# A change to a kernel

A Trainium2 kernel in raw Bass. Each change is traced through the code before it is run; then its result is given, and at the end why.

## The inputs

From the reference program:

~~~python
kernel_name = 'mk_flamingo_gated_d4_seqx_r4_73cd3e'
~~~

The reference program's inputs, by name, type and shape:

~~~text
x: float32 [16, 128, 256]
ctx_1024: float32 [16, 128, 256]
mask_BxSxS2_ik1: int32 [16, 128, 128]
g_xattn: float32 [4]
g_ffn: float32 [4]
L0_ffn_norm1_w: float32 [256]
L0_ffn_Wq: float32 [256, 256]
L0_ffn_Wk: float32 [256, 64]
L0_ffn_Wv: float32 [256, 64]
L0_ffn_Wo: float32 [256, 256]
L0_ffn_norm2_w: float32 [256]
L0_ffn_router_w: float32 [256, 8]
L0_ffn_router_b: float32 [8]
L0_ffn_W1: float32 [8, 256, 1024]
L0_ffn_b1: float32 [8, 1024]
L0_ffn_W2: float32 [8, 256, 1024]
L0_ffn_b2: float32 [8, 1024]
L0_ffn_W3: float32 [8, 1024, 256]
L0_ffn_b3: float32 [8, 256]
L1_xattn_Wq: float32 [256, 256]
L1_xattn_bq: float32 [256]
L1_xattn_Wk: float32 [256, 256]
L1_xattn_bk: float32 [256]
L1_xattn_Wv: float32 [256, 256]
L1_xattn_bv: float32 [256]
L1_xattn_Wo: float32 [256, 256]
L1_xattn_bo: float32 [256]
L1_ffn_sg_w: float32 [512, 256]
L1_ffn_su_w: float32 [512, 256]
L1_ffn_sd_w: float32 [256, 512]
L1_ffn_router_w: float32 [8, 256]
L1_ffn_routing_bias: float32 [8]
L1_ffn_wg: float32 [8, 512, 256]
L1_ffn_wu: float32 [8, 512, 256]
L1_ffn_wd: float32 [8, 256, 512]
L2_xattn_w_sim: float32 [768]
L2_xattn_b_sim: float32 [1]
L2_xattn_W_qv: float32 [1024, 256]
L2_xattn_b_qv: float32 [256]
L2_ffn_clip_x: float32 [1]
L2_ffn_clip_down: float32 [1]
L2_ffn_w_gate: float32 [704, 256]
L2_ffn_w_up: float32 [704, 256]
L2_ffn_w_down: float32 [256, 704]
L3_xattn_gamma: float32 [256]
L3_xattn_beta: float32 [256]
L3_ffn_Wg: float32 [4, 256]
L3_ffn_bg: float32 [4]
L3_ffn_Wi: float32 [1024, 256]
L3_ffn_Wo: float32 [256, 1024]
L3_ffn_A: float32 [4, 4, 256]
L3_ffn_B: float32 [4, 1024, 4]
~~~

## The kernel

This version passes the check below. Parts that the changes do not touch are left out, as marked.

~~~python
from contextlib import ExitStack
import numpy as np
import concourse.bass as bass
from concourse import mybir
ALU = mybir.AluOpType
ACT = mybir.ActivationFunctionType
AX = mybir.AxisListType.X
F32 = mybir.dt.float32
BF16 = mybir.dt.bfloat16
F32R = mybir.dt.float32r
I32 = mybir.dt.int32
U32 = mybir.dt.uint32
B, S, D = 16, 128, 256
P = 128
KD = D // P
T = B * S
# ... lines 17 to 23 left out
BANK = 512
NB = 8
ROUND = 12582912.0
SLOTS = 256
ROUTED = (2 * T + 8 * (SLOTS - 1)) // SLOTS
C_IDENT, C_DECAY, C_COS, C_SIN, C_CAUSAL, C_LESS, C_HEAD, C_IOTA, C_END = (
# ... lines 30 to 48 left out
    def __init__(self, eng, sem):
        self.eng, self.sem, self.n = eng, sem, 0
    def step(self, ins):
        ins.then_inc(self.sem, 1)
        self.n += 1
    def wait(self):
        self.eng.wait_ge(self.sem, self.n)
def build(nc, I, out):
    top = ExitStack()
    names = {}
    layer_sems = []
    def sb_in(ctx, name, shape, dt=F32):
        return ctx.enter_context(nc.sbuf_tensor(name, shape, dt))
    def sem(name):
        names[name] = names.get(name, 0) + 1
        assert names[name] == 1, name
        handle = nc.alloc_semaphore(name=name)
        layer_sems.append(handle)
        return handle
# ... lines 68 to 71 left out
    with top:
        X = sb_in(top, "X", [P, B, D])
        Z = sb_in(top, "Z", [P, B, D])
        CONST = sb_in(top, "CONST", [P, C_END])
        IDB = sb_in(top, "IDB", [P, P], BF16)
        GATES = sb_in(top, "GATES", [P, 8])
        STATS = sb_in(top, "STATS", [P, B, 6])
        MV = sb_in(top, "MV", [P, B, 2])
# ... lines 80 to 87 stand in the diff
            names["ZT"] = names.get("ZT", 0) + 1
            ZT = sb_in(ctx, f"ZT{names['ZT']}", [P, KD, T])
# ... lines 90 to 97 stand in the diff
        def stats(b, src):
            return nc.vector.bn_stats(STATS[:, b, :], src[:, b, :])
# ... lines 100 to 106 stand in the diff
                def _(sp):
                    for n in range(PARTS):
                        sp.dma_start(X[:, part(n), :], I["x"][part(n)].rearrange("b s d -> s b d")).then_inc(s_x[n], 16)
                    sp.dma_start(CONST[:, :], I["consts"]).then_inc(s_const, 16)
                    for i, g in enumerate(("g_xattn", "g_ffn")):
# ... lines 112 to 124 stand in the diff
                    nc.scalar.activation(GATES[:, :], GATES[:, :], ACT.Tanh).then_inc(s_gate, 1)
                @block.vector
                def _(dve):
                    for n in range(PARTS):
                        dve.wait_ge(s_x[n], 16)
                        for b in range(B)[part(n)]:
                            stats(b, X).then_inc(s_xs, 1)
# ... lines 132 to 155 left out
                def _(sp):
                    for dst, array in loads:
                        sp.dma_start(dst, array).then_inc(s_ld, 16)
                    if loads:
                        sp.wait_ge(s_ld, 16 * len(loads))
                @block.tensor
                def _(pe):
                    if turned:
                        for i in range(HB):
                            pe.wait_ge(s_zd, i + 1)
                            pe.wait_ge(s_za, i + 1)
                            turn_pair(i, Z, IDENT).then_inc(s_tr, 1)
# ... lines 168 to 251 left out
                def _(sp):
                    for tile, array in loads:
                        sp.dma_start(tile, array).then_inc(s_ld, 16)
                    if loads:
                        sp.wait_ge(s_ld, 16 * len(loads))
                @block.tensor
                def _(pe):
                    for i in range(pairs):
                        turn_pair(i, src, ident).then_inc(s_tr, 1)
                @block.vector
                def _(dve):
                    for i in range(0, pairs, 2):
                        dve.wait_ge(s_tr, i + 1)
                        nc.vector.tensor_copy(pair_target(dst, i), pair_bank(i, src.dtype)).then_inc(s_even, 1)
                @block.scalar
                def _(act):
                    for i in range(1, pairs, 2):
                        act.wait_ge(s_tr, i + 1)
                        nc.scalar.copy(pair_target(dst, i), pair_bank(i, src.dtype)).then_inc(s_odd, 1)
        def project(tag, W, sources, jobs_of, ones=None, loads=(), combine=None):
# ... lines 272 to 274 left out
            s_full, s_dve, s_act, s_one, s_ld = (
                sem(f"{tag}_{n}") for n in ("full", "emptied_dve", "emptied_act", "ones", "loaded"))
            emptied = lambda j: sum(jobs[i][1][4] == jobs[j][1][4] for i in range(j + 1))
            with nc.Block() as block:
                @block.sync
# ... lines 280 to 285 stand in the diff
                        pe.wait_ge(s_ld, 16 * len(loads))
                    for j, (n, (src, at, cols, r, eng, _)) in enumerate(jobs):
                        if j >= NB:
                            pe.wait_ge(s_dve if jobs[j - NB][1][4] == "dve" else s_act, emptied(j - NB))
# ... lines 290 to 310 left out
                def _(act):
                    run = empties(act, "act", s_act)
                    for n in range(BLOCKS):
                        run(n)
                @block.vector
                def _(dve):
# ... lines 317 to 323 left out
                    if combine is not None:
                        combine.end(dve)
                @block.gpsimd
# ... lines 327 to 334 stand in the diff
                if bias is None:
# ... lines 336 to 353 left out
                    def _(act):
                        act.wait_ge(s_ctx, 16)
                        for j in range(B // 2):
                            nc.scalar.activation(SQ[:, 2 * j:2 * j + 2, :], CTX[:, 2 * j:2 * j + 2, :],
                                                 ACT.Square).then_inc(s_sq, 1)
                    @block.tensor
                    def _(pe):
                        for j in range(B // 2):
                            pe.wait_ge(s_sq, j + 1)
                            nc.tensor.matmul(PS[:, j, :], CONST[:, C_DECAY:C_DECAY + P], SQ[:, 2 * j:2 * j + 2, :],
                                             start=True, stop=True).then_inc(s_r, 1)
# ... lines 365 to 382 left out
                    def _(pool):
                        for j in range(B // 2):
                            two = slice(2 * j, 2 * j + 2)
                            pool.wait_ge(s_t, j + 1)
                            nc.gpsimd.tensor_tensor(X[:, two, :], X[:, two, :], R[:, two, :], ALU.add).then_inc(s_x, 1)
# ... lines 388 to 511 left out
        def l0_attention():
            layernorm("l0a_ln", rms=True, have_stats=True)
            with ExitStack() as c:
                new_zt(c)
                AO = sb_in(c, "l0a_AO", [P, B, D])
                with ExitStack() as c2:
# ... lines 518 to 520 left out
                    with ExitStack() as c3:
                        W = sb_in(c3, "l0a_W", [P, KD, 2 * D + NG * DH])
                        XR = AO
                        with ExitStack() as c4:
# ... lines 525 to 527 left out
                            CS = sb_in(c4, "l0a_CS", [P, 4, P])
# ... lines 529 to 531 left out
                            with nc.Block() as block:
                                @block.sync
                                def _(sp):
                                    sp.dma_start(N1[:, :], I["norm1_rows"]).then_inc(s_n, 16)
                                    at = 0
                                    for w, n in (("L0_ffn_Wq", D), ("wk_rep", D), ("L0_ffn_Wv", NG * DH)):
                                        sp.dma_start(W[:, :, at:at + n],
                                                     I[w].rearrange("(k p) n -> p k n", p=P)).then_inc(s_w, 16)
# ... lines 540 to 546 stand in the diff
                                                         .rearrange("p b (i two) -> p b two i", two=2)[:, :, par, :])
                                table = lambda n: (CS[:, n, :].rearrange("p (o i) -> p o i", o=1)
# ... lines 549 to 596 left out
                                def _(pe):
                                    for i in range(B // 2):
                                        pe.wait_ge(s_xr, 2 * (i // (B // 4) + 1))
                                        turn_pair(i, XR, IDENT).then_inc(s_tr, 1)
# ... lines 601 to 630 left out
                def _(dve):
                    for j in range(B):
                        dve.wait_ge(s_full, j + 1)
                        empty(j, PS[:, j % NB, :]).then_inc(s_empty, 1)
                @block.scalar
                def _(act):
                    for j in range(B):
                        act.wait_ge(s_empty, j + 1)
                        if j >= 2:
                            act.wait_ge(s_then, j - 1)
                        then(j).then_inc(s_then, 1)
# ... lines 642 to 690 left out
                def _(pool):
                    pool.wait_ge(s_gb, 1)
                    for b in range(B):
                        nc.gpsimd.tensor_tensor(X[:, b, :], X[:, b, :], BIAS, ALU.add).then_inc(s_xb, 1)
# ... lines 695 to 709 left out
        def top_two(s_chain_name, c, dve, SRC, M8, IX, IXF, OH, experts):
# ... lines 711 to 718 left out
            iota = CONST[:, C_IOTA:C_IOTA + experts].rearrange("p (o e) -> p o e", o=1).broadcast_to([P, B, experts])
            for k in range(2):
                c.step(nc.vector.tensor_tensor(
# ... lines 722 to 728 stand in the diff
                M8 = sb_in(c, f"{tag}_M8", [P, B, 8])
                IX = sb_in(c, f"{tag}_IX", [P, B, 8], U32)
# ... lines 731 to 737 left out
                G = sb_in(c, f"{tag}_G", [P, 3, B])
                SL = sb_in(c, f"{tag}_SL", [P, 2, B, E8])
# ... lines 740 to 747 stand in the diff
                with nc.Block() as block:
                    @block.tensor
                    def _(pe):
# ... lines 751 to 754 left out
                        ins.then_inc(s_log, 1)
                        pe.wait_ge(s_sel, 1)
# ... lines 757 to 767 stand in the diff
                        if gating == "softmax":
# ... lines 769 to 774 stand in the diff
                        dve.wait_ge(s_log, 1)
# ... lines 776 to 854 left out
# ... lines 855 to 870 stand in the diff
# ... lines 871 to 874 left out
                self.s_up = [sem(f"{tag}_up_loaded{par}") for par in range(2)]
                self.s_down = [sem(f"{tag}_down_loaded{par}") for par in range(2)]
# ... lines 877 to 888 left out
            def first_tiles(self, sp):
                for j in range(2):
                    e = self.expert(sp, 0, j)
                    self.up(sp, e, j)
# ... lines 893 to 899 stand in the diff
            R = SLOTS // P
            RING = 4
            tiles = ROUTED
# ... lines 903 to 906 left out
            with ExitStack() as c:
# ... lines 908 to 912 left out
                CH = sb_in(c, f"{tag}_CH", [P, 2, KD, SLOTS], F32R)
                CL = sb_in(c, f"{tag}_CL", [P, 2, KD, SLOTS], F32R)
                SG = sb_in(c, f"{tag}_SG", [P, RING, SLOTS])
                HR = sb_in(c, f"{tag}_HR", [P, RING, SLOTS])
# ... lines 917 to 922 stand in the diff
                s_bias, s_row, s_store = ([sem(f"{tag}_{n}{par}") for par in range(2)]
                                          for n in ("down_bias", "rows_loaded", "stored"))
                (s_uh, s_ul, s_dh, s_dl, s_turn, s_ch, s_cl, s_up_done, s_silu, s_hr, s_hh, s_hl, s_y,
                 s_ycopy) = (sem(f"{tag}_{n}") for n in (
# ... lines 927 to 929 left out
# ... lines 930 to 937 stand in the diff
# ... lines 938 to 946 left out
                exists = lambda i, j: not isinstance(i, int) or 2 * i + j < tiles
                count = lambda i, j, f: NF * (2 * i + j) + f
                chunk_begun = lambda i, j, f, n: not isinstance(i, int) or count(i, j, f) >= n
                with nc.Block() as block:
# ... lines 951 to 961 stand in the diff
                                weights.up(sp, e, j)
# ... lines 963 to 970 left out
                        def down_bias(i, j):
                            e = weights.expert(sp, i, j)
                            if begun(i, j, 2):
                                sp.wait_ge(s_ycopy, 2 * i + j - 1)
# ... lines 975 to 977 left out
                        if bias:
                            down_bias(*LAST)
# ... lines 980 to 986 stand in the diff
                                for r in range(R):
                                    ins = nc.tensor.transpose(tb(j)[:, (k * R + r) * P:(k * R + r + 1) * P],
                                                              ROW[:, j % 2, r, k * P:(k + 1) * P], IDENT)
                            ins.then_inc(s_turn, 1)
# ... lines 991 to 1035 left out
                    def _(act):
# ... lines 1037 to 1065 left out
                            nc.scalar.copy(HH[:, j % 2, f, :], HR[:, f % RING, :]).then_inc(s_hh, 1)
# ... lines 1067 to 1076 stand in the diff
                                if chunk_begun(i, j, f, NF - 2):
                                    down_high(i, j - 1, f + 2)
                                if chunk_begun(i, j, f, 1):
                                    hidden_high(i, j, f - 1)
# ... lines 1081 to 1088 stand in the diff
                        turns(act, tile)
# ... lines 1090 to 1099 stand in the diff
                            j, f = j + f // NF, f % NF
                            if exists(i, j):
# ... lines 1102 to 1121 left out
                        def hidden_low(i, j, f):
                            j, f = j + f // NF, f % NF
                            dve.wait_ge(s_hh, count(i, j, f) + 1)
                            nc.vector.tensor_tensor(HL[:, j % 2, f, :], HR[:, f % RING, :],
                                                    HH[:, j % 2, f, :].bitcast(F32), ALU.subtract).then_inc(s_hl, 1)
                        def cols_low(i, j):
                            dve.wait_ge(s_ch, 2 * i + j + 1)
                            nc.vector.tensor_tensor(CL[:, j % 2, :, :], cols_v(tb(j)), CH[:, j % 2, :, :].bitcast(F32),
                                                    ALU.subtract).then_inc(s_cl, 1)
# ... lines 1131 to 1137 stand in the diff
                                ins = nc.vector.tensor_tensor(
                                    Y[:, j % 2, :, :], src,
# ... lines 1140 to 1142 left out
                            ins.then_inc(s_ycopy, 1)
# ... lines 1144 to 1158 left out
                        out_rows(*BEFORE_LAST)
# ... lines 1160 to 1196 stand in the diff
                        self.x_stats(dve, b - 1)
            def end(self, dve):
                self.x_stats(dve, B - 1)
# ... lines 1200 to 1206 stand in the diff
                                        (I["l0_b12"], I["l0_b3_rows"]))
                with ExitStack() as c2:
                    new_zt(c2)
                    XN = sb_in(c2, "l0m_XN", [P, B, D])
# ... lines 1211 to 1215 left out
                    with nc.Block() as block:
# ... lines 1217 to 1231 left out
                        def _(pe):
                            for i in range(B // 2):
                                pe.wait_ge(s_n, 2 * i + 2)
                                turn_pair(i, XN, IDENT).then_inc(s_tr, 1)
                        @block.vector
                        def _(dve):
# ... lines 1238 to 1243 left out
                            for b in range(B):
# ... lines 1245 to 1271 stand in the diff
                with ExitStack() as c1:
                    weights = ExpertWeights(c1, "l1m_e", 512, I["l1_up"], I["l1_down"], TE, None)
                    with ExitStack() as c2:
                        RW = sb_in(c2, "l1m_RW", [P, KD, 8])
                        RB = sb_in(c2, "l1m_RB", [P, 8])
                        SU = sb_in(c2, "l1m_SU", [P, KD, 2, 512])
                        SD = sb_in(c2, "l1m_SD", [P, 4, D])
                        layernorm("l1m_ln", have_stats=True, turned=True, loads=[
# ... lines 1280 to 1298 stand in the diff
                BLOCKS = (hi - lo) // R
                with ExitStack() as c:
                    CH = sb_in(c, f"{tag}_CH", [P, 2, KD, TOK], F32R)
                    CL = sb_in(c, f"{tag}_CL", [P, 2, KD, TOK], F32R)
# ... lines 1303 to 1305 left out
                    HL = sb_in(c, f"{tag}_HL", [P, 2, NF, TOK], F32R)
# ... lines 1307 to 1314 left out
                    with nc.Block() as block:
                        @block.sync
# ... lines 1317 to 1326 stand in the diff
                                for r in range(R):
# ... lines 1328 to 1440 left out
        def rows_softmax(tag, QT, extra_col, E, NMAX, mask=None, scale=1.0):
            with ExitStack() as c:
                RS = sb_in(c, f"{tag}_RS", [P, 2, B])
                LG = sb_in(c, f"{tag}_LG", [P, 4, S]) if mask else None
# ... lines 1445 to 1489 left out
                    def _(act):
                        for b in range(B):
                            act.wait_ge(s_max, b + 1)
                            src = LG[:, b % 4, :] if mask else PS[:, b % 4, 0:S]
                            nc.scalar.activation(E[:, b, :], src, ACT.Exp, bias=NMAX[:, b:b + 1],
                                                 accum_out=RS[:, 0, b:b + 1]).then_inc(s_exp, 1)
# ... lines 1496 to 1499 left out
                def _(pe):
                    for b in range(B):
                        ins = nc.tensor.transpose(PS[:, b // 4, (b % 4) * S:(b % 4 + 1) * S], E[:, b, :], IDENT)
                        if b % 4 == 3:
                            ins.then_inc(s_tr, 1)
# ... lines 1505 to 1509 left out
                def _(dve):
                    copies(dve, 0, nc.vector.tensor_copy)
                @block.scalar
                def _(act):
                    copies(act, 1, nc.scalar.copy)
# ... lines 1515 to 1569 left out
                    def _(sp):
                        for tile, array in ((WC[:, :, :], I["l2_wsim_cols"]), (W1[:, :, :, :], I["l2_w1_columns"]),
                                            (BS[:, :], I["l2_bsim_rows"]), (BQ[:, :], I["l2_bqv_rows"]),
                                            (WQ[:, :, :], I["L2_xattn_W_qv"].rearrange("(k p) n -> p k n", p=P))):
                            sp.dma_start(tile, array).then_inc(s_ld, 16)
# ... lines 1575 to 1841 left out
                def _(act):
                    for n, (src, ix) in enumerate(parts):
                        if n >= 2:
                            act.wait_ge(s_q, n - 1)
                        nc.scalar.activation(tmp(n, src), src, ACT.Identity, scale=inv_of(ix),
                                             bias=RND[0:src.shape[0], 0:1]).then_inc(s_r, 1)
# ... lines 1848 to 1859 left out
                def _(pool):
                    nc.gpsimd.partition_all_reduce(OUT[:, 2:3], PM, P, bass.bass_isa.ReduceOp.max).then_inc(s_ar, 1)
# ... lines 1862 to 1869 left out
        def l2_ffn():
# ... lines 1871 to 1873 left out
            with ExitStack() as c:
                CL = sb_in(c, "l2f_CL", [P, 2])
# ... lines 1876 to 1899 left out
                        def _(pool):
                            nc.gpsimd.memset(ONES[:, :], 1.0).then_inc(s_one, 1)
                            nc.gpsimd.memset(RND[:, :], ROUND).then_inc(s_one, 1)
                        @block.scalar
                        def _(act):
                            nc.scalar.activation(CL[:, :], CL[:, :], ACT.Exp, scale=-1.0).then_inc(s_cl, 1)
# ... lines 1906 to 2053 left out
                    def _(pool):
                        for b in range(B):
                            pool.wait_ge(s_t2, b + 1)
                            nc.gpsimd.tensor_tensor(X[:, b, :], X[:, b, :], T2(b), ALU.add).then_inc(s_x, 1)
# ... lines 2058 to 2102 left out
                    def _(sp):
                        for n in range(PARTS):
                            sp.dma_start(MI[:, n * PB:(n + 1) * PB, :],
                                         I["mask"][n * PB:(n + 1) * PB].rearrange("b q k -> q b k")).then_inc(s_mi[n], 16)
                        sp.dma_start(GB[:, :, :], I["l3_gb_rows"]).then_inc(s_gl, 16)
# ... lines 2108 to 2673 left out
        for n, steps in enumerate(layers):
# ... lines 2675 to 2705 left out
        e, _, _, ff = w.shape
        return w.reshape(e, KD, P, 2, ff).transpose(0, 2, 1, 3, 4)
    def down(w):
        e, ff, _ = w.shape
# ... lines 2710 to 2754 left out
~~~

## The check

Each version is built for the chip and then run in the instruction-level simulator with its race detector on. The run must end, and the outputs must be finite and agree with the reference within bounds. A version can fail by a data race, a semaphore race, a deadlock, NaN or inf, wrong values, a read of memory that it has not written, or a refusal by the build. The simulator fills memory that was never written with NaN and refuses most reads of bytes that still belong to an earlier tile.

## Change 1, to the kernel above

~~~diff
--- before.py
+++ after.py
@@ -80,8 +80,8 @@
         RSTD = sb_in(top, "RSTD", [P, B])
         SMALL = sb_in(top, "SMALL", [P, 4, B])
         PS = top.enter_context(nc.psum_tensor("PS", [P, NB, BANK], F32))
-        XS = nc.dram_tensor("rows_by_expert", (ROUTED * SLOTS, D), F32, kind="Internal").ap()
-        YS = nc.dram_tensor("results_by_expert", (ROUTED * SLOTS, D), F32, kind="Internal").ap()
+        TOKENS = nc.dram_tensor("rows_by_token", (T, D), F32, kind="Internal").ap()
+        YT = nc.dram_tensor("results_by_choice", (2 * T + ROUTED * SLOTS, D), F32, kind="Internal").ap()
         ZT = None
         def new_zt(ctx):
             nonlocal ZT
@@ -90,8 +90,7 @@
         IDENT = CONST[:, C_IDENT:C_IDENT + P]
         RND = sb_in(top, "RND", [P, 1])
         s_const = sem("const_loaded")
-        s_ctx, s_ctxT, s_zero = (nc.alloc_semaphore(name=n) for n in ("ctx_loaded", "ctxT_loaded", "xs_cleared"))
-        ZERO = sb_in(top, "ZERO", [P, D])
+        s_ctx, s_ctxT = (nc.alloc_semaphore(name=n) for n in ("ctx_loaded", "ctxT_loaded"))
         context = ExitStack()
         CTX = sb_in(context, "CTX", [P, B, D])
         CTXT = sb_in(context, "CTXT", [P, KD, T])
@@ -100,7 +99,7 @@
         def load():
             PARTS = 4
             s_x = [sem(f"x_loaded{n}") for n in range(PARTS)]
-            s_xs, s_gate, s_z0 = sem("x_stats"), sem("gates_done"), sem("zero_made")
+            s_xs, s_gate = sem("x_stats"), sem("gates_done")
             part = lambda n: slice(n * B // PARTS, (n + 1) * B // PARTS)
             with nc.Block() as block:
                 @block.sync
@@ -112,13 +111,6 @@
                         sp.dma_start(GATES[:, 4 * i:4 * i + 4], I[g + "_rows"]).then_inc(s_const, 16)
                     sp.dma_start(CTX[:, :, :], I["ctx_1024"].rearrange("b s d -> s b d")).then_inc(s_ctx, 16)
                     sp.dma_start(CTXT[:, :, :], I["ctx_T"].rearrange("(k p) t -> p k t", p=P)).then_inc(s_ctxT, 16)
-                    sp.wait_ge(s_z0, 1)
-                    n = XS.shape[0] // P
-                    sp.dma_start(XS.rearrange("(n p) d -> p n d", p=P),
-                                 ZERO[:, :].rearrange("p (o d) -> p o d", o=1).broadcast_to([P, n, D])).then_inc(s_zero, 16)
-                @block.gpsimd
-                def _(pool):
-                    nc.gpsimd.memset(ZERO[:, :], 0.0).then_inc(s_z0, 1)
                 @block.scalar
                 def _(act):
                     act.wait_ge(s_const, 48)
@@ -280,6 +272,8 @@
                 def _(sp):
                     for tile, array in loads:
                         sp.dma_start(tile, array).then_inc(s_ld, 16)
+                    if combine is not None:
+                        combine.load(sp)
                 @block.tensor
                 def _(pe):
                     if loads:
@@ -327,8 +321,6 @@
                 def _(pool):
                     if ones is not None:
                         nc.gpsimd.memset(ones, 1.0).then_inc(s_one, 1)
-                    if combine is not None:
-                        combine.gather(pool)
         def cols_job(src, at, dst, c, n, bias=None):
             def empty(bank):
                 target = dst[:, c, n * BANK:(n + 1) * BANK]
@@ -540,7 +532,6 @@
                                         at += n
                                     sp.wait_ge(s_w, 48)
                                     sp.wait_ge(s_ctxT, 16)
-                                    sp.wait_ge(s_zero, 16)
                                 HB = B // 2
                                 half = lambda h: slice(h * HB, (h + 1) * HB)
                                 parity = lambda h, par: (ZS[:, half(h), :]
@@ -722,7 +713,7 @@
                     OH[:, k, :, :], iota,
                     IXF[:, :, k:k + 1].broadcast_to([P, B, experts]), ALU.is_equal))
             c.wait()
-        def route(tag, RW, bias_rows, gating, gate, W12, SLOT, TE, expert_tiles):
+        def route(tag, RW, bias_rows, gating, gate, W12, ROWS, TAB, TE, expert_tiles):
             E8 = 8
             with ExitStack() as c:
                 L = sb_in(c, f"{tag}_L", [P, B, E8])
@@ -740,8 +731,25 @@
                 CMP = sb_in(c, f"{tag}_CMP", [P, expert_tiles, E8 - 1])
                 TEF = sb_in(c, f"{tag}_TEF", [P, expert_tiles])
                 IOTA_T = sb_in(c, f"{tag}_IOTA_T", [P, expert_tiles])
-                s_log, s_dve, s_sel, s_rank, s_logit, s_gate, s_iota, s_a = (
-                    sem(f"{tag}_{n}") for n in ("logits", "steps", "chosen", "ranks", "biased", "gate", "iota", "exp"))
+                CH = TAB.CHUNKS
+                SI = sb_in(c, f"{tag}_SI", [P, 2, B], I32)
+                AB = sb_in(c, f"{tag}_AB", [P, 2, 2 * B])
+                BLK = sb_in(c, f"{tag}_BLK", [P, CH])
+                POS = sb_in(c, f"{tag}_POS", [P, P])
+                PART = sb_in(c, f"{tag}_PART", [P, 1])
+                CODE = sb_in(c, f"{tag}_CODE", [P, 2 * B])
+                OB = sb_in(c, f"{tag}_OB", [P, 2 * B, P], BF16)
+                OA = sb_in(c, f"{tag}_OA", [P, 2 * B, CH], BF16)
+                OV = sb_in(c, f"{tag}_OV", [P, 2 * B, 2, CH], BF16)
+                TF = sb_in(c, f"{tag}_TF", [P, 3, CH])
+                TI = sb_in(c, f"{tag}_TI", [P, CH], U32)
+                s_log, s_dve, s_sel, s_rank, s_logit, s_gate, s_iota, s_a, s_rows, s_oa, s_ob, s_op, s_oc, s_tab = (
+                    sem(f"{tag}_{n}") for n in ("logits", "steps", "chosen", "ranks", "biased", "gate", "iota", "exp",
+                                                "rows_stored", "block_onehot", "place_onehot", "row_parts",
+                                                "block_parts", "table"))
+                QN = 2 * B // 4
+                quarter = lambda q: slice(q * QN, (q + 1) * QN)
+                table = PS[:, 3, 0:2 * CH]
                 logits = PS[:, 0, 0:B * E8].rearrange("p (b e) -> p b e", e=E8)
                 rank = PS[:, 1, 0:B * E8].rearrange("p (b e) -> p b e", e=E8)
                 sums = PS[:, 2, 0:B * E8].rearrange("p (b e) -> p b e", e=E8)
@@ -757,11 +765,35 @@
                         nc.tensor.matmul(rank, CONST[:, C_LESS:C_LESS + P], A[:, :, :],
                                          start=True, stop=True).then_inc(s_rank, 1)
                         nc.tensor.matmul(sums, ONES[:, :], A[:, :, :], start=True, stop=True).then_inc(s_rank, 1)
+                        for n in range(2 * B):
+                            if n % QN == 0:
+                                pe.wait_ge(s_ob, n // QN + 1)
+                                pe.wait_ge(s_op, n // QN + 1)
+                                pe.wait_ge(s_oc, n // QN + 1)
+                            ins = nc.tensor.matmul(table, OB[:, n, :], OV[:, n, :, :],
+                                                   start=(n == 0), stop=(n == 2 * B - 1))
+                        ins.then_inc(s_tab, 1)
+                    @block.sync
+                    def _(sp):
+                        sp.dma_start(TOKENS.rearrange("(b p) d -> p b d", p=P), ROWS[:, :, :]).then_inc(s_rows, 16)
+                        sp.wait_ge(s_rows, 16)
                     @block.gpsimd
                     def _(pool):
                         nc.gpsimd.iota(IOTA_T[:, :], pattern=[[1, expert_tiles]], base=0, channel_multiplier=0,
                                        allow_small_or_imprecise_dtypes=True).then_inc(s_iota, 1)
                         nc.gpsimd.memset(ONES[:, :], 1.0).then_inc(s_iota, 1)
+                        for tile, step, base, along in ((BLK, P, 0, 0), (POS, 1, 0, 0), (CODE, 1, -2 * B, 0),
+                                                        (PART, 1, 0, 1), (TF[:, 2, :], P, 0, 1)):
+                            nc.gpsimd.iota(tile[:, :], pattern=[[step, tile.shape[1]]], base=base,
+                                           channel_multiplier=along,
+                                           allow_small_or_imprecise_dtypes=True).then_inc(s_iota, 1)
+                        pool.wait_ge(s_iota, 7)
+                        for q in range(4):
+                            pool.wait_ge(s_oa, q + 1)
+                            nc.gpsimd.tensor_tensor(
+                                OV[:, quarter(q), 1, :], OA[:, quarter(q), :],
+                                CODE[:, quarter(q)].rearrange("p (n o) -> p n o", o=1).broadcast_to([P, QN, CH]),
+                                ALU.mult).then_inc(s_oc, 1)
                     @block.scalar
                     def _(act):
                         act.wait_ge(s_logit, 1)
@@ -769,6 +801,10 @@
                             nc.scalar.activation(G[:, 0, :], G[:, 0, :], ACT.Exp).then_inc(s_a, 1)
                         else:
                             nc.scalar.activation(L[:, :, :], L[:, :, :], ACT.Exp, scale=-1.0).then_inc(s_a, 1)
+                        act.wait_ge(s_iota, 7)
+                        for q in range(4):
+                            act.wait_ge(s_oa, q + 1)
+                            nc.scalar.mul(OV[:, quarter(q), 0, :], OA[:, quarter(q), :], PART[:, 0:1]).then_inc(s_op, 1)
                     @block.vector
                     def _(dve):
                         c = Chain(dve, s_dve)
@@ -855,16 +891,43 @@
                         for k in range(2):
                             c.step(nc.vector.tensor_reduce(G[:, k, :], SL[:, k, :, :], AX, ALU.add))
                         c.wait()
-                        for k in range(2):
-                            c.step(nc.vector.tensor_copy(SLOT[:, k, :], G[:, k, :]))
+                        slot = G[:, 0:2, :].rearrange("p k b -> p (k b)")
+                        c.step(nc.vector.tensor_copy(SI[:, :, :], G[:, 0:2, :]))
                         c.wait()
-        def scatter(pool, ROWS, SLOT, s_sc):
-            for b in range(B):
-                for k in range(2):
-                    nc.gpsimd.indirect_dma_start(
-                        out=XS[:, :], out_offset=bass.IndirectOffsetOnAxis(ap=SLOT[:, k, b:b + 1], axis=0),
-                        in_=ROWS[:, b, :], in_offset=None).then_inc(s_sc, 16)
-            pool.wait_ge(s_sc, 32 * B)
+                        c.step(nc.vector.tensor_scalar(SI[:, :, :], SI[:, :, :], P - 1, None, ALU.bitwise_and))
+                        c.wait()
+                        c.step(nc.vector.tensor_copy(AB[:, 1, :], SI[:, :, :].rearrange("p k b -> p (k b)")))
+                        c.wait()
+                        c.step(nc.vector.tensor_tensor(AB[:, 0, :], slot, AB[:, 1, :], ALU.subtract))
+                        c.wait()
+                        dve.wait_ge(s_iota, 7)
+                        row = lambda t, n: t.rearrange("p (o n) -> p o n", o=1).broadcast_to([P, QN, n])
+                        col = lambda t, n: t.rearrange("p (n o) -> p n o", o=1).broadcast_to([P, QN, n])
+                        for q in range(4):
+                            nc.vector.tensor_tensor(OA[:, quarter(q), :], row(BLK[:, :], CH),
+                                                    col(AB[:, 0, quarter(q)], CH), ALU.is_equal).then_inc(s_oa, 1)
+                            nc.vector.tensor_tensor(OB[:, quarter(q), :], row(POS[:, :], P),
+                                                    col(AB[:, 1, quarter(q)], P), ALU.is_equal).then_inc(s_ob, 1)
+                        dve.wait_ge(s_tab, 1)
+                        c.step(nc.vector.tensor_copy(TF[:, 1, :], table[:, 0:CH]))
+                        c.wait()
+                        c.step(nc.vector.scalar_tensor_tensor(out=TF[:, 0, :], in0=table[:, CH:2 * CH], scalar=float(P),
+                                                              in1=TF[:, 1, :], op0=ALU.mult, op1=ALU.add))
+                        c.wait()
+                        c.step(nc.vector.tensor_scalar(TI[:, :], TF[:, 0, :], float(2 * T), None, ALU.add))
+                        c.step(nc.vector.tensor_scalar(TF[:, 1, :], TF[:, 0, :], 0.0, None, ALU.is_equal))
+                        c.wait()
+                        c.step(nc.vector.tensor_scalar(TAB.TOKEN[:, :], TI[:, :], T - 1, None, ALU.bitwise_and))
+                        c.step(nc.vector.tensor_tensor(TF[:, 1, :], TF[:, 1, :], TF[:, 2, :], ALU.mult))
+                        c.step(nc.vector.tensor_scalar(TF[:, 0, :], TF[:, 0, :], float(2 * T), None, ALU.add))
+                        c.wait()
+                        c.step(nc.vector.tensor_tensor(TAB.CHOICE[:, :], TF[:, 0, :], TF[:, 1, :], ALU.add))
+                        c.wait()
+        class SlotTables:
+            CHUNKS = ROUTED * SLOTS // P
+            def __init__(self, c, tag):
+                self.TOKEN = sb_in(c, f"{tag}_TOKEN", [P, self.CHUNKS], U32)
+                self.CHOICE = sb_in(c, f"{tag}_CHOICE", [P, self.CHUNKS], U32)
         class ExpertWeights:
             def __init__(self, c, tag, FF, WUP, WDOWN, TE, bias):
                 self.FF, self.WUP, self.WDOWN, self.TE, self.bias = FF, WUP, WDOWN, TE, bias
@@ -893,7 +956,7 @@
                     if self.bias:
                         self.up_bias(sp, e, j)
                     self.down(sp, e, j)
-        def expert_tiles(tag, weights):
+        def expert_tiles(tag, weights, TAB):
             FF, bias, U, DN = weights.FF, weights.bias, weights.U, weights.DN
             s_up, s_down = weights.s_up, weights.s_down
             NF = FF // P
@@ -917,6 +980,8 @@
                 HH = sb_in(c, f"{tag}_HH", [P, 2, NF, SLOTS], F32R)
                 HL = sb_in(c, f"{tag}_HL", [P, 2, NF, SLOTS], F32R)
                 Y = sb_in(c, f"{tag}_Y", [P, 2, R, D])
+                AT = sb_in(c, f"{tag}_AT", [P, 2, 2, R], U32)
+                s_from, s_to = sem(f"{tag}_gather_rows"), sem(f"{tag}_put_rows")
                 if bias:
                     BU = weights.BU
                     BD = sb_in(c, f"{tag}_BD", [P, 2, D])
@@ -930,8 +995,6 @@
                 hb = lambda f: PS[:, f % RING, :]
                 tb = lambda j: PS[:, 4 + j % 2, :]
                 yb = lambda j: PS[:, 6 + j % 2, :]
-                xs_v = XS.rearrange("(t r p) d -> t p r d", r=R, p=P)
-                ys_v = YS.rearrange("(t r p) d -> t p r d", r=R, p=P)
                 cols_v = lambda v: v.rearrange("p (k s) -> p k s", k=KD)
                 def turns(eng, body):
                     for j in range(2):
@@ -951,11 +1014,6 @@
                     @block.sync
                     def _(sp):
                         def load(i, j):
-                            t = 2 * i + j
-                            if begun(i, j, 2):
-                                sp.wait_ge(s_turn, t - 1)
-                            sp.dma_start(ROW[:, j, :, :], xs_v[bass.ds(t, 1), :, :, :]
-                                         .rearrange("o p r d -> (o p) r d")).then_inc(s_row[j], 16)
                             if begun(i, j, 2):
                                 e = weights.expert(sp, i, j)
                                 sp.wait_ge(s_ul, count(i, j - 1, 0))
@@ -980,7 +1038,7 @@
                     @block.tensor
                     def _(pe):
                         def turn(i, j):
-                            pe.wait_ge(s_row[j % 2], 16 * (i + j // 2 + 1))
+                            pe.wait_ge(s_row[j % 2], 16 * R * (i + j // 2 + 1))
                             if begun(i, j, 2):
                                 pe.wait_ge(s_cl, 2 * i + j - 1)
                             for k in range(KD):
@@ -1067,10 +1125,6 @@
                         def cols_high(i, j):
                             act.wait_ge(s_turn, 2 * i + j + 1)
                             nc.scalar.copy(CH[:, j % 2, :, :], cols_v(tb(j))).then_inc(s_ch, 1)
-                        def put(i, j):
-                            act.wait_ge(s_ycopy, 2 * i + j + 1)
-                            act.dma_start(ys_v[bass.ds(2 * i + j, 1), :, :, :].rearrange("o p r d -> (o p) r d"),
-                                          Y[:, j % 2, :, :]).then_inc(s_store[j % 2], 16)
                         def tile(i, j):
                             for f in range(NF):
                                 up_high(i, j, f + 2)
@@ -1081,8 +1135,6 @@
                                 silu(i, j, f)
                                 if f == NF // 2 and exists(i, j + 1):
                                     cols_high(i, j + 1)
-                                if f == NF // 2 and begun(i, j, 2):
-                                    put(i, j - 2)
                         up_high(0, 0, 0)
                         up_high(0, 0, 1)
                         cols_high(0, 0)
@@ -1090,10 +1142,6 @@
                         hidden_high(*LAST, NF - 1)
                         for f in range(2, NF):
                             down_high(*LAST, f)
-                        put(*BEFORE_LAST)
-                        put(*LAST)
-                        for par in range(2):
-                            act.wait_ge(s_store[par], 16 * ((tiles + 1 - par) // 2))
                     @block.vector
                     def _(dve):
                         def up_low(i, j, f):
@@ -1131,7 +1179,7 @@
                         def out_rows(i, j):
                             dve.wait_ge(s_y, count(i, j + 1, 0))
                             if begun(i, j, 2):
-                                dve.wait_ge(s_store[j % 2], 16 * (i + j // 2))
+                                dve.wait_ge(s_store[j % 2], 16 * R * (i + j // 2))
                             src = yb(j).rearrange("p (r d) -> p r d", r=R)
                             if bias:
                                 dve.wait_ge(s_bias[j % 2], 16 * (i + j // 2 + 1))
@@ -1160,37 +1208,83 @@
                         out_rows(*LAST)
                     @block.gpsimd
                     def _(pool):
+                        def gather_from(i, j):
+                            t = 2 * i + j
+                            if begun(i, j, 2):
+                                pool.wait_ge(s_turn, t - 1)
+                            nc.gpsimd.tensor_copy(AT[:, 0, j % 2, :], TAB.TOKEN[:, bass.ds(R * t, R)]).then_inc(s_from, 1)
+                        def gather(j):
+                            for r in range(R):
+                                nc.gpsimd.indirect_dma_start(
+                                    out=ROW[:, j % 2, r, :], out_offset=None, in_=TOKENS[:, :],
+                                    in_offset=bass.IndirectOffsetOnAxis(ap=AT[:, 0, j % 2, r:r + 1], axis=0)
+                                ).then_inc(s_row[j % 2], 16)
+                        def put_to(i, j):
+                            if begun(i, j, 2):
+                                pool.wait_ge(s_store[j % 2], 16 * R * (i + j // 2))
+                            nc.gpsimd.tensor_copy(AT[:, 1, j % 2, :],
+                                                  TAB.CHOICE[:, bass.ds(R * (2 * i + j), R)]).then_inc(s_to, 1)
+                        def put(j):
+                            for r in range(R):
+                                nc.gpsimd.indirect_dma_start(
+                                    out=YT[:, :],
+                                    out_offset=bass.IndirectOffsetOnAxis(ap=AT[:, 1, j % 2, r:r + 1], axis=0),
+                                    in_=Y[:, j % 2, r, :], in_offset=None).then_inc(s_store[j % 2], 16)
                         def tile(i, j):
+                            t = 2 * i + j
                             for f in range(NF):
+                                if f == 1 and exists(i, j + 3):
+                                    pool.wait_ge(s_from, t + 4)
+                                if f == PUT and begun(i, j, 1):
+                                    pool.wait_ge(s_to, t)
+                                    pool.wait_ge(s_ycopy, t)
                                 pool.wait_ge(s_dh, count(i, j, f) + 1)
                                 nc.gpsimd.tensor_tensor(DL[:, f % RING, :], DN[:, j, f, :],
                                                         DH[:, f % RING, :].bitcast(F32), ALU.subtract).then_inc(s_dl, 1)
+                                if f == 0:
+                                    if exists(i, j + 3):
+                                        gather_from(i, j + 3)
+                                    if begun(i, j, 1):
+                                        put_to(i, j - 1)
+                                if f == 1 and exists(i, j + 3):
+                                    gather(j + 3)
+                                if f == PUT and begun(i, j, 1):
+                                    put(j - 1)
+                        PUT = max(3, NF // 2)
+                        for j in range(3):
+                            gather_from(0, j)
+                            pool.wait_ge(s_from, j + 1)
+                            gather(j)
                         turns(pool, tile)
+                        put_to(*LAST)
+                        pool.wait_ge(s_to, tiles)
+                        pool.wait_ge(s_ycopy, tiles)
+                        put(LAST[1])
+                        for par in range(2):
+                            pool.wait_ge(s_store[par], 16 * R * ((tiles + 1 - par) // 2))
         class Combine:
             RING = 8
-            def __init__(self, c, tag, W12, SLOT):
-                self.W12, self.SLOT = W12, SLOT
-                self.GA = sb_in(c, f"{tag}_GA", [P, self.RING, D])
+            def __init__(self, c, tag, W12):
+                self.W12 = W12
+                self.GA = sb_in(c, f"{tag}_GA", [P, self.RING, 2, D])
                 self.s_g = [sem(f"{tag}_gathered{r}") for r in range(self.RING)]
                 self.s_used, self.s_st = (sem(f"{tag}_{n}") for n in ("used", "stats"))
-            def gather(self, pool):
-                for n in range(2 * B):
-                    if n >= self.RING:
-                        pool.wait_ge(self.s_used, n - self.RING + 1)
-                    nc.gpsimd.indirect_dma_start(
-                        out=self.GA[:, n % self.RING, :], out_offset=None, in_=YS[:, :],
-                        in_offset=bass.IndirectOffsetOnAxis(ap=self.SLOT[:, n % 2, n // 2:n // 2 + 1], axis=0)
-                    ).then_inc(self.s_g[n % self.RING], 16)
+            def load(self, sp):
+                by_block = YT[0:2 * T, :].rearrange("(k b p) d -> b p k d", k=2, p=P)
+                for b in range(B):
+                    if b >= self.RING:
+                        sp.wait_ge(self.s_used, 2 * (b - self.RING + 1))
+                    sp.dma_start(self.GA[:, b % self.RING, :, :], by_block[b]).then_inc(self.s_g[b % self.RING], 16)
             def x_stats(self, dve, b):
                 dve.wait_ge(self.s_used, 2 * b + 2)
                 stats(b, X).then_inc(self.s_st, 1)
             def sequence(self, dve, b):
                 for k in range(2):
-                    n = 2 * b + k
-                    dve.wait_ge(self.s_g[n % self.RING], 16 * (n // self.RING + 1))
                     if k:
-                        dve.wait_ge(self.s_used, n)
-                    nc.vector.scalar_tensor_tensor(out=X[:, b, :], in0=self.GA[:, n % self.RING, :],
+                        dve.wait_ge(self.s_used, 2 * b + 1)
+                    else:
+                        dve.wait_ge(self.s_g[b % self.RING], 16 * (b // self.RING + 1))
+                    nc.vector.scalar_tensor_tensor(out=X[:, b, :], in0=self.GA[:, b % self.RING, k, :],
                                                    scalar=self.W12[:, k, b:b + 1], in1=X[:, b, :],
                                                    op0=ALU.mult, op1=ALU.add).then_inc(self.s_used, 1)
                     if k == 0 and b >= 1:
@@ -1200,7 +1294,7 @@
         def l0_moe():
             c = carried
             W12 = sb_in(c, "l0m_W12", [P, 2, B])
-            SLOT = sb_in(c, "l0m_SLOT", [P, 2, B], U32)
+            TAB = SlotTables(c, "l0m")
             with ExitStack() as c1:
                 TE = sb_in(c1, "l0m_TE", [P, ROUTED], I32)
                 weights = ExpertWeights(c1, "l0m_e", 1024, I["l0_up"], I["l0_down"], TE,
@@ -1245,27 +1339,24 @@
                                 nc.vector.scalar_tensor_tensor(out=XN[:, b, :], in0=Z[:, b, :],
                                                                scalar=SMALL[:, 3, b:b + 1], in1=N2[:, :],
                                                                op0=ALU.mult, op1=ALU.mult).then_inc(s_n, 1)
-                    route("l0m_r", RW, RB[:, :], "softmax", 4, W12, SLOT, TE, ROUTED)
-                    s_sc, s_xh = sem("l0m_scattered"), sem("l0m_x_h")
+                    route("l0m_r", RW, RB[:, :], "softmax", 4, W12, XN, TAB, TE, ROUTED)
+                    s_xh = sem("l0m_x_h")
                     with nc.Block() as block:
                         @block.sync
                         def _(sp):
                             weights.first_tiles(sp)
-                        @block.gpsimd
-                        def _(pool):
-                            scatter(pool, XN, SLOT, s_sc)
                         @block.vector
                         def _(dve):
                             nc.vector.scalar_tensor_tensor(out=X[:, :, :], in0=Z[:, :, :], scalar=GATES[:, 4:5],
                                                            in1=X[:, :, :], op0=ALU.mult, op1=ALU.add).then_inc(s_xh, 1)
-                expert_tiles("l0m_e", weights)
+                expert_tiles("l0m_e", weights, TAB)
             l1_tiles()
             with ExitStack() as c1:
-                l1_keys_values(Combine(c1, "l0m_c", W12, SLOT))
+                l1_keys_values(Combine(c1, "l0m_c", W12))
         def l1_moe():
             with ExitStack() as c:
                 W12 = sb_in(c, "l1m_W12", [P, 2, B])
-                SLOT = sb_in(c, "l1m_SLOT", [P, 2, B], U32)
+                TAB = SlotTables(c, "l1m")
                 TE = sb_in(c, "l1m_TE", [P, ROUTED], I32)
                 new_zt(c)
                 shared = SharedExpert(c, "l1m_sh", 512, 5)
@@ -1280,19 +1371,17 @@
                             (RB[:, :], I["l1_rb_rows"]),
                             (RW[:, :, :], I["l1_rw_t"].rearrange("(k p) n -> p k n", p=P)),
                             (SU[:, :, :, :], I["l1_shared_up"]), (SD[:, :, :], I["l1_shared_down"])])
-                        route("l1m_r", RW, RB[:, :], "sigmoid", 5, W12, SLOT, TE, ROUTED)
-                        s_sc = sem("l1m_scattered")
-                        shared.run("l1m_sh1", 0, B // 2, split=(SU, SD), on_sp=weights.first_tiles,
-                                   on_pool=lambda pool: scatter(pool, Z, SLOT, s_sc))
-                    expert_tiles("l1m_e", weights)
-                combine = Combine(c, "l1m_c", W12, SLOT)
-                shared.run("l1m_sh2", B // 2, B, on_pool=combine.gather, combine=combine)
+                        route("l1m_r", RW, RB[:, :], "sigmoid", 5, W12, Z, TAB, TE, ROUTED)
+                        shared.run("l1m_sh1", 0, B // 2, split=(SU, SD), on_sp=weights.first_tiles)
+                    expert_tiles("l1m_e", weights, TAB)
+                combine = Combine(c, "l1m_c", W12)
+                shared.run("l1m_sh2", B // 2, B, on_sp=combine.load, combine=combine)
         class SharedExpert:
             def __init__(self, c, tag, FF, gate):
                 self.FF, self.gate = FF, gate
                 self.UH, self.UL = (sb_in(c, f"{tag}_U{n}", [P, KD, 2, FF], F32R) for n in "HL")
                 self.DH, self.DL = (sb_in(c, f"{tag}_D{n}", [P, FF // P, D], F32R) for n in "HL")
-            def run(self, tag, lo, hi, split=None, on_sp=None, on_pool=None, combine=None):
+            def run(self, tag, lo, hi, split=None, on_sp=None, combine=None):
                 UH, UL, DH, DL = self.UH, self.UL, self.DH, self.DL
                 NF, TOK = self.FF // P, 256
                 R = TOK // P
@@ -1317,10 +1406,6 @@
                         def _(sp):
                             if on_sp is not None:
                                 on_sp(sp)
-                        @block.gpsimd
-                        def _(pool):
-                            if on_pool is not None:
-                                on_pool(pool)
                         @block.tensor
                         def _(pe):
                             def down(n):
~~~

### Trace

1. The diff, in order.
   - DRAM: XS and YS become TOKENS (2048 rows) and YT (4096 + 5888 rows). ROUTED = 6136 // 256 = 23.
   - ZERO, its memset, its DMA and `s_zero` go.
   - `project`: sync runs `combine.load`; the pool gather goes.
   - `route`: one-hot tables, a matmul into PSUM bank 3, the store of ROWS into TOKENS, and new semaphores.
   - `scatter` goes; SlotTables arrives with CHUNKS = 46.
   - `expert_tiles`: row loads and result stores move to pool indirect DMAs. AT, `s_from`, `s_to` are new; `s_row` and `s_store` count 32 per tile.
   - Combine: GA has 8 slots of [2, D], loaded by plain DMAs.
   - `l0_moe`, `l1_moe`, `SharedExpert.run`: callers follow; `on_pool` goes.

2. Removal of ZERO. XS was cleared because padding slots were read. Is an unwritten row now read? TOKENS gets all 16 blocks from `ROWS[:, :, :]`, and `sp.wait_ge(s_rows, 16)` ends that block. Every row 0..2047 is written, provided each index is below 2048.

3. Table arithmetic. CODE is n - 32 for n = k*16 + b, PART is p. The matmul over tokens gives, at place and block, p and n - 32. TF0 = 128*(n-32) + p, from -4096 to -1, and 0 for an empty slot, so zero marks empty without collision. TI = TF0 + 4096; `& T - 1` gives the token, and an empty slot gives 4096 & 2047 = 0. CHOICE is the choice number, or 4096 + 128*ch + p when empty; the last is 4096 + 5887 = 9983, inside 9984 rows. All destinations are unique, as the Trainium skill requires of an indirect scatter. Values up to 127 and down to -32 are exact in bf16.

4. Ordering inside `route`. Seven pool increments of `s_iota`: two old, five new (BLK, POS, CODE, PART, TF[:,2]). DVE, ACT and pool wait for 7. OA and OB quarters raise `s_oa` and `s_ob`; ACT fills OV[..0..], pool OV[..1..], disjoint bytes. PE waits q+1 on `s_ob`, `s_op`, `s_oc` for each 8 matmuls, n = 0, 8, 16, 24. `start=(n == 0)` clears bank 3, used by no other printed group here. DVE reads only after `s_tab`. The Trainium skill says MATMULs complete in program order, so one increment on the last covers all 32.

5. The DVE tail. Is TF[:,1] overwritten while being read? Its copy is waited, then `scalar_tensor_tensor` is waited, then TI and the comparison issue, then a wait. The next three steps write TOKEN, TF1 and TF0, with none reading another's output; then a wait, then CHOICE. `scalar_tensor_tensor` has one PSUM input, which is allowed. This closes.

6. Gather counts. Prologue: gather_from 0, 1, 2, where tile 2 waits `s_turn` 1. Gathers are two DMAs, so `s_row[0]` reaches 32 for tile 0, 64 for tile 2, matching `16 * R * (i + j // 2 + 1)`. Tile 2 is issued only after turn 0, which itself waited for 32; two tiles never share a running count. At tile t, gather_from(t+3) waits `s_turn` t+2, so tile t+1 has been transposed, hence its gather has landed: both ROW and AT of that parity are free. `s_from` then is t+4, the value awaited.

7. Could pool block PE there? Pool holds DL of tile t chunk 1 until turn t+1. ACT makes DH of (t, 0) at its own tile t, f = NF-2, since `down_high(i, j - 1, f + 2)`. It takes columns of t+1 at f = NF/2. With NF = 8 that came earlier; with NF = 4 both are at f = 2 and the column copy waits for the same turn, whose rows were gathered at pool tile t-2. PE's turn call is left out, but no printed wait makes it depend on DL (t, 1).

8. Put counts. At tile t, put_to(t-1) makes `s_to` = t, and `s_ycopy` >= t means out_rows(t-1) is done. For j = 0 the index is -1: j % 2 = 1, j // 2 = -1, so the wait is 32*(i-1), the number of odd tiles below. For LAST = (11, 0) it waits 352 = 32*11. The final waits are 32*12 and 32*11, for 12 even and 11 odd tiles. DVE waits the same multiples before rewriting Y. Does pool withhold DL (t, PUT) from something that out_rows(t-1) needs? `s_y` of t-1 needs only DL of t-1; where DVE calls out_rows in its loop is left out. PUT is 4 for NF = 8 and 3 for NF = 4, and DL has four ring slots.

9. Last trips. `exists` returns true for a register i. If a loop trip has t = 20 or 21, gather_from(t+3) would slice TOKEN at 46 or 48 of 46 columns. Tile 22 is LAST with integer i = 11, where exists(11, 3) is false. The safe case needs i = 10 to be an integer as well. The lines of `turns` after `for j in range(2):` are left out, so the bound of its register loop is not shown. The printed passing calls look ahead by one tile (`exists(i, j + 1)`), which would not by itself force two unrolled rounds at the end. This stays open as a risk of access out of bounds.

10. Combine. `by_block[b]` is [p, k, d] over choice k*2048 + b*128 + p, matching W12[:, k, b]. All 4096 rows are put before the pool's final store waits. Slot reuse at b = 8 waits `s_used` 2, which is both uses of b = 0; b = 15 waits 16. DVE waits 16*(b//8+1) on a semaphore per slot. The second use waits 2b+1 for X. This closes.

11. Space and operands. Route grows by about 18.5 KiB, Combine by 8 KiB, and ZERO returns 1 KiB; a total cannot be formed. Pool instructions touch SBUF only, and indirect DMAs are issued from the pool, as the Trainium skill asks.

12. Weighing. Arithmetic, counts, buffer reuse and row coverage all close in the printed code. The riskiest new access is the three-tile-ahead read of TOKEN at the end of the register loop; what it guards with is `exists(i, j + 3)`, exact for integer rounds only. Below it stands the timing of the put against DVE's hidden order. Neither is shown to fail by the printed lines, so the forecast is a pass, with real doubt about the last trips.

Verdict before the run: it passes the check (chance of passing: 60 in 100).

### Result

The version passed the check.

## Why change 1 passed

A near version failed with a data race:

~~~text
RaceCondition: Single-core race (core 0)
WRITE(l0m_e_AT) without proper synchronization with prior op READ(l0m_e_AT) that updates l0m_e_stored0 to 16, but this WRITE only waited on l0m_e_stored0 >= 0.
Prior Instruction I-5742 :  PL DMACopy out=[dt.float32@results_by_choice_set:[[256, 9984], [1, 256]]] in=[dt.float32@l0m_e_Y_set:[[1024, 128], [1, 256]], dt.uint32@l0m_e_AT_set+4:[[8, 128], [1, 1]], R[Pool_last_index_5740]] queue=qPoolDynamic mode=Copy oob_is_err=True cce_op=AluOpType.bypass single_packet=False ant_dge_precooked=False  update:S[l0m_e_stored0]+=16
[cut]
~~~

From that version to this one:

~~~diff
--- before.py
+++ after.py
@@ -1222,5 +1222,5 @@
                         def put_to(i, j):
                             if begun(i, j, 2):
-                                pool.wait_ge(s_ycopy, 2 * i + j)
+                                pool.wait_ge(s_store[j % 2], 16 * R * (i + j // 2))
                             nc.gpsimd.tensor_copy(AT[:, 1, j % 2, :],
                                                   TAB.CHOICE[:, bass.ds(R * (2 * i + j), R)]).then_inc(s_to, 1)
~~~

The place most easily broken is the rewrite of `AT[:, 1, j % 2, :]`, the scatter offsets, which `put_to` reuses every second tile while a DMA may still be reading them.

The near version waited `s_ycopy >= 2 * i + j` there. For tile 2 that is 2: out_rows of tiles 0 and 1 are done. It says nothing of tile 0's two scatters, which add to `s_store[0]`. The message agrees: I-5742 reads `l0m_e_AT_set+4`, that is `AT[:, 1, 0, 0]`, and raises `l0m_e_stored0` to 16, while the write had waited for 0. The printed part does not name the writing instruction; it is likely tile 2's `nc.gpsimd.tensor_copy`.

This version waits `s_store[j % 2] >= 16 * R * (i + j // 2)`: 32 for tile 2, which is both scatters of tile 0, and 352 for tile 22, eleven even tiles before it. Sharing the Pool queue orders nothing here.

The deciding rule comes from the message: a compute engine's write over bytes that an issued DMA reads must be ordered after that DMA's completion, as by a wait on its semaphore, made by that engine or by one that it has then waited for. The Trainium skill names the completion semaphore as the ordering that a kernel author has. The gather half is covered through `s_row` and `s_turn`.

On a chip. No chip run of this version is shown, and a pass in the simulator leaves that open.

The trace in hindsight. Step 8 decided it: it counts the `s_store` wait in `put_to` correctly, 32*(i-1) for an odd tile and 352 for the last. It ties that wait to store counts and to Y, and does not say that it protects the put half of AT; step 6 frees AT only for the gathers.

Step 9 rested on the left-out lines of `turns`, and steps 7 and 8 on left-out PE and DVE loop lines. The pass settles, for the build and the simulator, the out-of-bounds doubt over `exists(i, j + 3)`, the doubt over Pool blocking, and the space total of step 11.

To carry over. When row stores become indirect DMAs with a small reused offset tile, check that each rewrite of the offsets by a compute engine is ordered after the completion of the DMA that reads them, as by a wait on its completion semaphore or through an engine that has waited on it; a wait on the data's producer does not cover it where that producer was not itself ordered after that DMA's completion.
